# A change to a kernel

A Trainium2 kernel in raw Bass. Each change is traced through the code before it is run; then its result is given, and at the end why.

## The inputs

From the reference program:

~~~python
kernel_name = 'mk_decoder_postln_d2_seqx_r8_e2c3ec'
~~~

The reference program's inputs, by name, type and shape:

~~~text
x: float32 [8, 100, 128]
ctx_1024: float32 [8, 1444, 128]
L0_attn_in_proj_w: float32 [512, 128]
L0_attn_conv_w: float32 [256, 4]
L0_attn_conv_b: float32 [256]
L0_attn_x_proj_w: float32 [40, 256]
L0_attn_dt_proj_w: float32 [256, 8]
L0_attn_dt_proj_b: float32 [256]
L0_attn_A_log: float32 [256, 16]
L0_attn_D: float32 [256]
L0_attn_conv_wb: float32 [256, 4]
L0_attn_conv_bb: float32 [256]
L0_attn_x_proj_wb: float32 [40, 256]
L0_attn_dt_proj_wb: float32 [256, 8]
L0_attn_dt_proj_bb: float32 [256]
L0_attn_A_b_log: float32 [256, 16]
L0_attn_D_b: float32 [256]
L0_attn_out_proj_w: float32 [128, 256]
L0_xattn_Wq: float32 [128, 128]
L0_xattn_bq: float32 [128]
L0_xattn_Wk: float32 [128, 128]
L0_xattn_bk: float32 [128]
L0_xattn_Wv: float32 [128, 128]
L0_xattn_bv: float32 [128]
L0_xattn_Wo: float32 [128, 128]
L0_xattn_bo: float32 [128]
L0_ffn_w_freq_real: float32 [128, 128]
L0_ffn_w_freq_imag: float32 [128, 128]
L0_ffn_bias: float32 [128]
L1_attn_Wq: float32 [128, 128]
L1_attn_bq: float32 [128]
L1_attn_Wk: float32 [128, 32]
L1_attn_bk: float32 [32]
L1_attn_Wv: float32 [128, 32]
L1_attn_bv: float32 [32]
L1_attn_Wo: float32 [128, 128]
L1_attn_bo: float32 [128]
L1_xattn_Wq: float32 [128, 512]
L1_xattn_Wk: float32 [128, 512]
L1_xattn_Wv: float32 [128, 512]
L1_xattn_Wo: float32 [512, 128]
L1_xattn_bo: float32 [128]
L1_ffn_router_prob: float32 [4, 256, 4]
L1_ffn_norm_w: float32 [128]
L1_ffn_norm_b: float32 [128]
L1_ffn_q_w: float32 [128, 128]
L1_ffn_q_b: float32 [128]
L1_ffn_k_w: float32 [128, 128]
L1_ffn_k_b: float32 [128]
L1_ffn_v_w: float32 [128, 128]
L1_ffn_v_b: float32 [128]
L1_ffn_o_w: float32 [128, 128]
L1_ffn_o_b: float32 [128]
~~~

## The kernel

This version passes the check below. Parts that the changes do not touch are left out, as marked.

~~~python
from contextlib import ExitStack
import numpy as np
import concourse.bass as bass
from concourse import mybir
F32 = mybir.dt.float32
BF16 = mybir.dt.bfloat16
ALU = mybir.AluOpType
ACT = mybir.ActivationFunctionType
X_AXIS = mybir.AxisListType.X
D = 128
B, L = 8, 100
T = B * L
HT = T // 2
S = 1444
NST, DR, NC = 16, 8, 4
KT = 12
# ... lines 17 to 22 stand in the diff
TERMS = [(0, 0), (0, 1), (0, 2), (1, 0), (1, 1), (2, 0)]
def build(nc, a):
    with ExitStack() as ctx:
        def sb(name, shape, dt=F32):
            return ctx.enter_context(nc.sbuf_tensor(name, shape, dt))
        def sem(name):
            return ctx.enter_context(nc.semaphore(name))
        X_ = [sb("x_even", [128, T]), sb("x_odd", [128, T])]
        X = [x[:, :] for x in X_]
# ... lines 32 to 34 left out
        CT = [sb("ctxT0", [128, S]), sb("ctxT1", [128, S])]
        wts = {}
# ... lines 37 to 41 left out
        PS = ctx.enter_context(nc.psum_tensor("ps", [128, 8, 512], F32))
        def carve(at):
            pos = [at]
            def f32(n):
                pos[0] += n
                assert pos[0] <= ARENA_W, pos[0]
                return arena[:, pos[0] - n:pos[0]]
            def b16(n):
                return f32((n + 1) // 2).bitcast(BF16)
            return f32, b16
# ... lines 52 to 55 left out
        ld = {g: sem("ld_" + g) for g in LOADS}
        z_ready, mean_ready, cent_ready, sq_ready = sem("z_ready"), sem("mean_ready"), sem("cent_ready"), sem("sq_ready")
        var_ready, ln_ready, rstd_ready, x_ready = sem("var_ready"), sem("ln_ready"), sem("rstd_ready"), sem("x_ready")
        op_done = sem("op_done")
        out_stored = sem("out_stored")
        ctx_ld = [sem("ctx_loaded0"), sem("ctx_loaded1")]
        def pe_ln(n, src, ready, count):
            for j in range(2):
                nc.tensor.wait_ge(ready, count + j + 1)
# ... lines 65 to 68 left out
        def dve_ln(n, src, dst, ready):
            for j in range(2):
                nc.vector.wait_ge(mean_ready, 2 * (n - 1) + j + 1)
                nc.vector.tensor_tensor(half(CEN, j), half(src, j), PS[:, j, 0:HT], ALU.subtract).then_inc(cent_ready, 1)
            for j in range(2):
                nc.vector.wait_ge(rstd_ready, 2 * (n - 1) + j + 1)
                nc.vector.tensor_tensor(half(dst, j), half(CEN, j), half(SQ, j), ALU.mult).then_inc(ready, 1)
        def act_ln(k):
# ... lines 77 to 79 left out
            for j in range(2):
                nc.scalar.wait_ge(var_ready, 2 * (k - 1) + j + 1)
                nc.scalar.activation(half(SQ, j), PS[:, 2 + j, 0:HT], ACT.Ln, bias=wts["eps"][:, 0:1]).then_inc(ln_ready, 1)
# ... lines 83 to 93 left out
        def pe_x(k):
            nc.tensor.wait_ge(x_ready, 2 * k)
        f32, b16 = carve(0)
# ... lines 97 to 123 left out
        inproj, xp_ready, pads, sz_ready = sem("inproj"), sem("xp_ready"), sem("pads_zero"), sem("sz_ready")
        tap0, conv_dve, u_ready = sem("tap0"), sem("conv_dve"), sem("u_ready")
        xproj, bc_hi, bc_r1, bc_mid, bc_ready, dtr_ready = sem("xproj"), sem("bc_hi"), sem("bc_r1"), sem("bc_mid"), sem("bc_ready"), sem("dtr_ready")
        dtproj, sp_act, relu_ready, dt_ready, dtu_ready = sem("dtproj"), sem("sp_act"), sem("relu_ready"), sem("dt_ready"), sem("dtu_ready")
        sel_ready, aexp, aneg, diag_ready = sem("sel_ready"), sem("aexp"), sem("aneg"), sem("diag_ready")
        dec_zeroed, b_copied = sem("dec_zeroed"), sem("b_copied")
        dec_ready, win_ready, scanned, g_ready = sem("dec_ready"), sem("win_ready"), sem("scanned"), sem("g_ready")
        b_ready, c_ready, y_added, yz_ready = sem("b_bcast"), sem("c_bcast"), sem("y_added"), sem("yz_ready")
        def pe_mamba():
            nc.tensor.wait_ge(ld["mamba"], 16 * LOADS["mamba"])
            for e in range(4):
                for j in range(2):
                    m = nc.tensor.matmul(PS[:, 2 * e + j, 0:HT], wts["w_in"][:, e * 128:(e + 1) * 128], half(X[0], j), start=True, stop=True)
# ... lines 137 to 143 left out
                        m = nc.tensor.matmul(PS[:, 2 * d + j, 0:HT], wts["w_xp"][:, d, h, :], half(U[d][h], j), start=(h == 0), stop=(h == 1))
# ... lines 145 to 163 left out
            def bcast(bank, which, d, done):
                for j in range(2):
                    m = nc.tensor.matmul(PS[:, bank + j, 0:HT], which, BC[d][:, j * HT:(j + 1) * HT], start=True, stop=True)
                m.then_inc(done, 1)
            def sel(n, c):
                return SEL_FLAT[:, bass.ds(n * 128 + c * NST * 128, 128)] if not isinstance(n, int) else SEL[:, n + c * NST, :]
            def add_y(m_, h, last):
                nc.tensor.wait_ge(g_ready, 2 * m_ + h + 3)
                for j in range(2):
                    m = nc.tensor.matmul(PS[:, 4 + 2 * h + j, 0:HT], wts["ident"][:, :], half(G[h], j), start=False, stop=last, skip_group_check=True)
# ... lines 174 to 179 left out
            def state(n, d, ahead, after):
# ... lines 181 to 186 left out
                if after:
                    nc.tensor.wait_ge(g_ready, 2 * m_ + 4)
# ... lines 189 to 203 left out
        def tap(d, h, k):
            at = k if d == 0 else 2 * (NC - 1) - k
# ... lines 206 to 208 left out
        def act_mamba():
            nc.scalar.wait_ge(ld["mamba"], 16 * LOADS["mamba"])
# ... lines 211 to 220 left out
            for d in range(2):
                for h in range(2):
                    nc.scalar.activation(by_batch(CACC[d][h]), tap(d, h, 0), ACT.Identity,
                                         bias=wts["conv_b"][:, 2 * d + h:2 * d + h + 1], scale=wts["conv_w"][:, 4 * (2 * d + h):4 * (2 * d + h) + 1]).then_inc(tap0, 1)
            nc.scalar.activation(SEL, wts["sel32"][:, :].unsqueeze(2).broadcast_to([128, 2 * NST, 128]), ACT.Copy).then_inc(sel_ready, 1)
# ... lines 226 to 231 left out
            for d in range(2):
                nc.scalar.wait_ge(xproj, d + 1)
                nc.scalar.activation(two(BC[d]), PS[:, 2 * d:2 * d + 2, 0:HT], ACT.Copy).then_inc(bc_hi, 1)
                nc.scalar.activation(two(DTR[d])[32:32 + DR], PS[32:32 + DR, 2 * d:2 * d + 2, 0:HT], ACT.Copy).then_inc(dtr_ready, 1)
            for d in range(2):
                for h in range(2):
# ... lines 238 to 240 left out
                    nc.scalar.activation(two(v), PS[:, 4 + 2 * h:6 + 2 * h, 0:HT], ACT.Abs, bias=wts["dt_b"][:, n:n + 1]).then_inc(sp_act, 1)
# ... lines 242 to 244 left out
                    nc.scalar.activation(v, v, ACT.Ln, bias=wts["one"][:, 0:1]).then_inc(sp_act, 1)
            nc.scalar.wait_ge(aneg, 1)
            def copy_b(m_, k):
# ... lines 248 to 250 left out
                nc.scalar.activation(two(BSB[k]), PS[:, 0:2, 0:HT], ACT.Copy).then_inc(b_copied, 1)
            def decay(n, d, k, copy):
                m_ = n + d * NST
                cols = (1, L) if d == 0 else (0, L - 1)
                for h in range(2):
                    nc.scalar.wait_ge(scanned, 2 * m_ + h + 3)
                    nc.scalar.activation(by_batch(DEC[d][h])[:, :, cols[0]:cols[1]], by_batch(DT[d][h])[:, :, cols[0]:cols[1]], ACT.Exp,
                                         scale=ANEG[:, bass.ds(n + (2 * d + h) * NST, 1)]).then_inc(dec_ready, 1)
# ... lines 259 to 270 left out
        def pool_mamba():
            nc.gpsimd.wait_ge(dtu_ready, 4)
            for d in range(2):
                with nc.gpsimd.Fori(0, NST // 2) as pair:
                    for k in range(2):
                        m_ = pair * 2 + (k + d * NST)
                        nc.gpsimd.wait_ge(b_copied, m_ + 1)
                        for h in range(2):
                            nc.gpsimd.wait_ge(scanned, 2 * m_ + h + 1)
                            nc.gpsimd.tensor_tensor(WIN[k][h], DTU[d][h], BSB[k], ALU.mult).then_inc(win_ready, 1)
        def dve_mamba():
# ... lines 282 to 286 left out
            nc.vector.wait_ge(ld["mamba"], 16 * LOADS["mamba"])
            for d in range(2):
                for h in range(2):
                    nc.vector.tensor_scalar(DIAG[d][h], wts["ident"][:, :], wts["d_skip"][:, 2 * d + h:2 * d + h + 1], None, ALU.mult).then_inc(diag_ready, 1)
            for d in range(2):
                for h in range(2):
                    n = 2 * d + h
                    nc.vector.wait_ge(tap0, n + 1)
                    for k in range(1, NC):
# ... lines 296 to 298 left out
                        nc.vector.scalar_tensor_tensor(out=c, in0=tap(d, h, k), scalar=wts["conv_w"][:, 4 * n + k:4 * n + k + 1],
                                                       in1=c, op0=ALU.mult, op1=ALU.add).then_inc(conv_dve, 1)
            nc.vector.wait_ge(aexp, 1)
            nc.vector.tensor_scalar(ANEG, ANEG, -1.0, None, ALU.mult).then_inc(aneg, 1)
            for d in range(2):
# ... lines 304 to 307 left out
                nc.vector.tensor_tensor(two(R1)[64:128], PS[64:128, 2 * d:2 * d + 2, 0:HT], two(BC[d])[64:128], ALU.subtract).then_inc(bc_r1, 1)
# ... lines 309 to 311 left out
                nc.vector.tensor_tensor(BC[d][96:128], R1[96:128], BC[d][96:128], ALU.subtract).then_inc(bc_ready, 1)
            for d in range(2):
                for h in range(2):
# ... lines 315 to 321 left out
                    nc.vector.tensor_tensor(DTU[d][h], DT[d][h], U[d][h], ALU.mult).then_inc(dtu_ready, 1)
            for d in range(2):
                with nc.vector.Fori(0, NST // 2) as pair:
                    for k in range(2):
                        m_ = pair * 2 + (k + d * NST)
                        for h in range(2):
                            nc.vector.wait_ge(dec_ready, 2 * m_ + h + 1)
                            nc.vector.wait_ge(win_ready, 2 * m_ + h + 1)
                            nc.vector.wait_ge(g_ready, 2 * m_ + h + 1)
                            if d == 0:
                                i = nc.vector.tensor_tensor_scan(H[h], DEC[d][h], WIN[k][h], 0.0, ALU.mult, ALU.add)
                            else:
                                i = nc.vector.tensor_tensor_scan(H[h][:, ::-1], DEC[d][h][:, ::-1], WIN[k][h][:, ::-1], 0.0, ALU.mult, ALU.add)
                            i.then_inc(scanned, 1)
                        nc.vector.wait_ge(c_ready, m_ + 1)
                        for h in range(2):
                            nc.vector.wait_ge(y_added, 2 * m_ + h + 1)
                            nc.vector.wait_ge(scanned, 2 * m_ + h + 5)
                            nc.vector.tensor_tensor(two(G[h]), two(H[h]), PS[:, 2:4, 0:HT], ALU.mult).then_inc(g_ready, 1)
            nc.vector.wait_ge(y_added, 2 + 4 * NST)
            nc.vector.wait_ge(sz_ready, 2)
            for h in range(2):
                nc.vector.tensor_tensor(two(YZ[h]), two(SZ[h]), PS[:, 4 + 2 * h:6 + 2 * h, 0:HT], ALU.mult).then_inc(yz_ready, 1)
            dve_residual(1, None)
        f32, b16 = carve(0)
        KST = [b16(8 * S).rearrange("p (g n) -> p g n", g=8) for _ in range(2)]
# ... lines 348 to 365 stand in the diff
        PRO = 5
# ... lines 367 to 375 stand in the diff
        mx_mm, mx_read, mxc_ready, mt_mm = sem("mx_mm"), sem("mx_read"), sem("mxc_ready"), sem("mt_mm")
        den_mm, rd_ready, accn_ready = sem("den_mm"), sem("rd_ready"), sem("accn_ready")
        def job(name, b, more):
            bank, turn = JOBS[more][name]
            return bank, b * 4 + (PRO + 1 + turn)
# ... lines 381 to 387 stand in the diff
                    body(pair * 2 + u, u, 2)
            body(B - 2, 0, 1)
            body(B - 1, 1, 0)
        def waits(engine, *pairs):
            for _, n in pairs:
                if not isinstance(n, int):
                    engine.lower_val(n)
            for semaphore, n in pairs:
                engine.wait_ge(semaphore, n)
        def own_register(engine, value):
            if isinstance(value, int):
# ... lines 399 to 402 left out
        def loads_until(b, u, n):
            return (b - u) * (n // 2) + n
        def pe_k(c, u, bank, free):
            at, n = KC[c]
            nc.tensor.wait_ge(job_free[bank], free)
            nc.tensor.matmul(PS[:, 6 + bank, 0:n], wts["l0_wk"][:, :], CT[u][:, at:at + n], start=True, stop=True).then_inc(k_mm, 1)
        def pe_v(c, u, bank, free):
            nc.tensor.wait_ge(job_free[bank], free)
            for i in range(4):
                n = rows(4 * c + i)
                at = (4 * c + i) * 128
# ... lines 414 to 431 stand in the diff
            for j in range(2):
                nc.tensor.matmul(PS[:, 4 + j, 0:HT], wts["l0_wq"][:, :], half(X[1], j), start=True, stop=True).then_inc(q_mm, 1)
            n = 0
            for b in range(2):
                nc.tensor.wait_ge(ctx_ld[b], 16)
                for c in range(3):
                    pe_k(c, b, n % 2, n // 2 + 1)
                    n += 1
            for c in range(3):
# ... lines 441 to 449 stand in the diff
                nc.tensor.wait_ge(exp_done, b * UNITS + (4 * kt + 4 + 3))
                for p in range(8):
                    r, j = p // 4, p % 4
                    m = nc.tensor.matmul(PS[32 * j:32 * j + 32, 5, 2 * L * r:2 * L * (r + 1)], VA[u][:, kt, p, :], PT[kt % 2][:, p * 2 * L:(p + 1) * 2 * L],
                                         start=(kt == 0 and r == 0), stop=(kt == KT - 1), skip_group_check=True)
                m.then_inc(pt_free, 1)
            def body(b, u, more):
# ... lines 457 to 465 stand in the diff
                        for i in range(2):
                            p = 2 * g + i
                            m = nc.tensor.matmul(PS[0:n, unit % 3, i * 2 * L:(i + 1) * 2 * L], KST[u][0:97, p, kt * 128:kt * 128 + n], QS[u][0:97, p * 2 * L:(p + 1) * 2 * L],
                                                 start=(i == 0), stop=True, skip_group_check=True)
                        m.then_inc(unit_done, 1)
                        if more:
                            for _ in range(max_units(kt, g)):
                                pe_max(nxt, 1 - u, following)
# ... lines 474 to 476 left out
                    if more and kt in V_AT:
                        pe_v(V_AT.index(kt), 1 - u, *job(f"V{V_AT.index(kt)}", b, more))
                    if more == 2 and kt in K_AT:
                        if kt == K_AT[0]:
# ... lines 481 to 487 stand in the diff
                nc.tensor.wait_ge(job_free[bank], free)
                nc.tensor.matmul(PS[:, 6 + bank, 0:HT], wts["seld"][:, :], AS, start=True, stop=True).then_inc(den_mm, 1)
            steps(nc.tensor, body)
            pe_out(ACC0, wts["l0_wo"], accn_ready, B + 1, 4)
        def ctx_count(b, u):
            return loads_until(b, u, 16)
        def pe_out(acc, w, ready, count, n):
            nc.tensor.wait_ge(ready, count)
            for j in range(2):
# ... lines 497 to 510 stand in the diff
                nc.scalar.activation(half(QP[0], j), half(Q32, j), ACT.Copy).then_inc(q_hi, 1)
# ... lines 512 to 521 stand in the diff
                    nc.scalar.wait_ge(pt_free, b * KT + kt + 1)
                    for g in range(4):
                        unit = 4 * kt + g
# ... lines 525 to 536 stand in the diff
                nc.scalar.activation(RD, PS[:, 6 + bank, 0:HT], ACT.Ln).then_inc(job_free[bank], 1)
# ... lines 538 to 544 stand in the diff
            nc.gpsimd.wait_ge(job_free[bank], free + 1)
# ... lines 546 to 570 stand in the diff
        def dve_vev(c, u, b, bank):
            nc.vector.wait_ge(v_mm, b * 3 + c + 1)
            bias = wts["l0_bv"][:, :].rearrange("p (g n) -> p g n", g=8)
            last = c == 2
            for i in range(4):
                n = rows(4 * c + i)
# ... lines 577 to 590 stand in the diff
                nc.vector.wait_ge(q_mm, j + 1)
                nc.vector.tensor_scalar(half(Q32, j), PS[:, 4 + j, 0:HT], wts["l0_bq"][:, 0:1], DH0, ALU.add, ALU.mult).then_inc(q_cut, 1)
            nc.vector.wait_ge(q_hi, 2)
            nc.vector.wait_ge(q_cut, 2)
            nc.vector.tensor_tensor(QR, Q32, QP[0], ALU.subtract).then_inc(q_cut, 1)
            nc.vector.wait_ge(q_cut, 3)
# ... lines 597 to 615 stand in the diff
                    if more:
                        for g in range(4):
                            for _ in range(max_units(kt, g)):
                                dve_max(nxt, b + 1)
# ... lines 620 to 627 stand in the diff
            steps(nc.vector, body)
            dve_residual(2, wts["l0_bo"][:, 0:1])
        def sp_queries(dst, done, b):
            for t, (pq, _) in enumerate(TERMS):
                for s in range(2):
                    r0 = 16 * t + 8 * s
                    nc.sync.dma_start(dst[r0:r0 + 8, :].rearrange("d (p s q) -> d p s q", p=8, s=2)[:, :, s, :],
                                      a["q_parts"][pq].rearrange("(p s d) n -> s d p n", s=2, d=8)[s][:, :, bass.ds(b * L, L)]).then_inc(done, 16)
        def sp_kstore(c, kb, u, after=()):
            at, n = KC[c]
# ... lines 638 to 644 stand in the diff
            for t, (_, pk) in enumerate(TERMS):
                nc.sync.dma_start(KST[u][16 * t:16 * t + 16, :, at:at + n],
# ... lines 647 to 678 stand in the diff
                        sp_kload(c, b + 2, u)
                if more:
                    sp_mrow(b + 1, 1 - u, job("M", b, more))
                if more == 2:
                    sp_kstore(2, b + 2, u, [(unit_done, b * UNITS + UNITS)])
                    sp_kload(2, b + 2, u)
            steps(nc.sync, body)
        f32, _ = carve(STAGE5_HIGH + 6 * 1024)
        PT_F, QT_F, MIX = f32(128), f32(128), f32(128)
        ft_mm, ft_ev = sem("ft_mm"), sem("ft_ev")
# ... lines 689 to 707 left out
        SMALL_SEMS = {s: sem("small_" + s) for s in (
            "k_zero", "qk_mm", "v_mm", "q_ready", "k_ready", "va_zero", "va_one", "v_ready", "kb_loaded", "qb_loaded0", "qb_loaded1",
            "vb_loaded0", "vb_loaded1", "s_mm", "max_ready", "subtracted", "exp_done", "t_mm", "pt_ready", "pv_done", "as_ready",
# ... lines 711 to 743 left out
        def pe_small(q):
# ... lines 745 to 768 left out
            def body(b, u, more):
                for r in range(q.R):
                    i, par = b * q.R + r, (u * q.R + r) % 2
                    nc.tensor.wait_ge(s["exp_done"], q.before("exp_done") + i + 1)
                    nc.tensor.wait_ge(s["pt_ready"], q.before("pt_ready") + i + 1)
                    for h in range(8):
                        m = nc.tensor.transpose(PS[0:L, 4 + h // 4, h % 4 * L:(h % 4 + 1) * L], q.SS[par][0:L, h * L:(h + 1) * L], wts["ident"][0:L, 0:L])
# ... lines 776 to 785 left out
                    for g in range(groups):
                        j, c = g % 4, g // 4
                        at = (4 * r + g) * 32
# ... lines 789 to 801 left out
        def dve_small(q):
            s = q.s
            nc.vector.wait_ge(s["qk_mm"], q.before("qk_mm") + 1)
            nc.vector.tensor_scalar(two(q.QF), PS[:, 0:2, 0:HT], wts[q.w + "bq"][:, 0:1], q.scale, ALU.add, ALU.mult).then_inc(s["q_ready"], 1)
            nc.vector.memset(q.VA, 0.0).then_inc(s["va_zero"], 1)
            nc.vector.wait_ge(s["va_zero"], q.before("va_zero") + 1)
            nc.vector.memset(q.VA[:, :, :, 16:17], 1.0).then_inc(s["va_one"], 1)
            bias = wts[q.w + "bv"][0:L, :].rearrange("p (g n) -> p g n", g=8)
# ... lines 810 to 814 left out
            def maxima(i, par):
# ... lines 816 to 818 left out
                nc.vector.tensor_reduce(nm, sc, X_AXIS, ALU.max).then_inc(s["max_ready"], 1)
                nc.vector.wait_ge(s["max_ready"], q.before("max_ready") + i + 1)
                nc.vector.wait_ge(s["t_mm"], q.before("t_mm") + i + 1)
                nc.vector.tensor_tensor(q.SS[par][0:L, :].rearrange("p (j h n) -> p j h n", j=2, h=4), sc,
                                        nm.unsqueeze(3).broadcast_to([L, 2, 4, L]), ALU.subtract).then_inc(s["subtracted"], 1)
# ... lines 824 to 834 left out
        def act_small(q):
            s = q.s
            nc.scalar.wait_ge(s["qk_mm"], q.before("qk_mm") + 2)
            nc.scalar.activation(two(q.KF), PS[:, 2:4, 0:HT], ACT.Identity, bias=wts[q.w + "bk"][:, 0:1]).then_inc(s["k_ready"], 1)
            def expo(i, par):
                nc.scalar.wait_ge(s["subtracted"], q.before("subtracted") + i + 3)
                nc.scalar.activation(q.SS[par][0:L, :], q.SS[par][0:L, :], ACT.Exp).then_inc(s["exp_done"], 1)
            expo(0, 0)
            expo(1, 1)
            def body(b, u, more):
                for r in range(q.R):
# ... lines 846 to 848 left out
                    nc.scalar.activation(two(q.PT[par][0:L, :]), PS[0:L, 4:6, 0:HT], ACT.Copy).then_inc(s["pt_ready"], 1)
# ... lines 850 to 857 left out
        def pool_small(q):
            s = q.s
            nc.gpsimd.wait_ge(x_ready, q.arena_free)
            nc.gpsimd.memset(q.KB, 0.0).then_inc(s["k_zero"], 1)
            def body(b, u, more):
                for r in range(q.R):
                    i, par = b * q.R + r, (u * q.R + r) % 2
                    nc.gpsimd.wait_ge(s["rd_ready"], q.before("rd_ready") + i + 1)
                    nc.gpsimd.tensor_tensor(q.ACC[:, 2 * r:2 * r + 2, bass.ds(b * L, L)], q.AS[par].rearrange("p (c n) -> p c n", c=2),
                                            q.RD[par].rearrange("p (c n) -> p c n", c=2), ALU.mult).then_inc(s["acc_ready"], 1)
            steps_small(nc.gpsimd, q, body)
        def sp_small(q):
# ... lines 870 to 875 left out
            def queries(b, u):
                nc.sync.dma_start(q.QB[u], q.QF[:, bass.ds(b * L, L)]).then_inc(s[f"qb_loaded{u}"], 16)
            def values(b, u):
                nc.sync.dma_start(q.VB[u][0:L, :], q.VA_FLAT[0:L, bass.ds(b * 256, 256)]).then_inc(s[f"vb_loaded{u}"], 16)
# ... lines 880 to 893 left out
        f32, b16 = carve(0)
# ... lines 895 to 905 left out
        f32, _ = carve(STAGE5_HIGH)
# ... lines 907 to 915 left out
        unit5, exp5, pv5, ds5, den5, ln5, rd5, co5, init5, initp5 = (sem(n) for n in ("unit5", "exp5", "pv5", "ds5", "den5", "ln5", "rd5", "co5", "init5", "initp5"))
# ... lines 917 to 928 left out
        def pe_max5(unit, u, b):
            c, h = unit // 8, unit % 8
            at, n = KC[c]
# ... lines 932 to 935 left out
            nc.tensor.matmul(PS[0:L, 2 + unit % 2, 0:n], QH5[u][:, h * L:(h + 1) * L], CH[:, at:at + n], start=True, stop=True).then_inc(mx5_mm, 1)
        def pe_mt5(b):
            nc.tensor.wait_ge(mxc5, b + 1)
            nc.tensor.wait_ge(ln5, b if not isinstance(b, int) else max(b, 1))
            nc.tensor.transpose(PS[0:8, 6, 0:L], MXC5[0:L, 0:8], wts["ident"][0:L, 0:L]).then_inc(mt5_mm, 1)
# ... lines 941 to 991 left out
        def act_xattn5():
            for n in range(16):
                h, j = n // 2, n % 2
                nc.scalar.wait_ge(q5_mm, n + 1)
                nc.scalar.activation(QPJ.rearrange("p (b h n) -> p b h n", b=B, h=8)[:, 4 * j:4 * j + 4, h, :],
                                     PS[:, n % 4, 0:HT].rearrange("p (b n) -> p b n", b=4), ACT.Copy, scale=64.0 ** -0.5).then_inc(q5_ev, 1)
            def turned(b):
# ... lines 999 to 1001 left out
                nc.scalar.activation(MB5[0:8, :], PS[0:8, 6, 0:L], ACT.Copy).then_inc(mb5, 1)
# ... lines 1003 to 1020 left out
        def pool_xattn5():
            nc.gpsimd.wait_ge(x_ready, 8)
# ... lines 1023 to 1033 left out
        def dve_xattn5():
            nc.vector.wait_ge(x_ready, 8)
# ... lines 1036 to 1047 left out
            def maximum(unit, b):
                c, h = unit // 8, unit % 8
                nc.vector.wait_ge(mx5_mm, b * U5 + unit + 1)
                nc.vector.tensor_reduce(MX5[0:L, h, c:c + 1], PS[0:L, 2 + unit % 2, 0:KC[c][1]], X_AXIS, ALU.max).then_inc(mx5_read, 1)
            def maxc(b):
# ... lines 1053 to 1055 left out
                nc.vector.tensor_reduce(MXC5[0:L, 0:8], MX5[0:L, :, :], X_AXIS, ALU.max, negate=True).then_inc(mxc5, 1)
# ... lines 1057 to 1074 left out
        def sp_context(b, u):
            nc.sync.dma_start(QB5[u], QPJ[:, bass.ds(b * (8 * L), 8 * L)]).then_inc(qb5_ld[u], 16)
            nc.sync.dma_start(CT[u][:, :], a["ctx_t"][bass.ds(b, 1)].rearrange("b p n -> (b p) n")).then_inc(c5_ld[u], 16)
            flat = a["ctx"].rearrange("b s d -> (b s) d")
            nc.sync.dma_start(CN[u][:, 0:KT - 1, :], flat[bass.ds(b * S, 128 * (KT - 1)), :].rearrange("(t p) d -> p t d", p=128)).then_inc(cn_ld[u], 16)
            nc.sync.dma_start(CN[u][0:KLAST, KT - 1, :], flat[bass.ds(b * S + 128 * (KT - 1), KLAST), :]).then_inc(cn_ld[u], 16)
# ... lines 1081 to 1083 left out
        def sp_xattn5():
# ... lines 1085 to 1088 left out
            def body(b, u, more):
                if more:
                    waits(nc.sync, (unit5, b * U5 + 1), (pv5, b * KT + 2))
# ... lines 1092 to 1094 left out
        xn_core, xn_ready, x_twice = sem("xn_core"), sem("xn_ready"), sem("x_twice")
        XN = CT[0][:, 0:T]
        gqa = Small(4, None, 16, 8.0 ** -0.5, "g_", X[1], x_ready, 6)
        mha = Small(6, gqa, 8, 128.0 ** -0.5, "f_", XN, xn_ready, 4)
        for q in (gqa, mha):
            q.KB_FLAT = q.KB.rearrange("p b n -> p (b n)")
            q.VA_FLAT = q.VA.rearrange("p b g n -> p (b g n)")
        def by_expert(v, e):
            return v.rearrange("p (b e n) -> p b e n", e=4, n=L // 4)[:, :, e, :]
        def dve_expert_input():
            for e in range(4):
                if e == 0:
                    nc.vector.wait_ge(xn_core, 2)
                nc.vector.tensor_scalar(by_expert(XN, e), by_expert(CEN, e), wts["f_nw"][:, e:e + 1], wts["f_nb"][:, e:e + 1], ALU.mult, ALU.add).then_inc(xn_ready, 1)
# ... lines 1109 to 1116 left out
        def dve_twice_x():
            nc.vector.tensor_scalar(Z, X[1], 2.0, None, ALU.mult).then_inc(x_twice, 1)
# ... lines 1119 to 1121 left out
                nc.vector.wait_ge(op_done, 10 + j + 1)
                for e in range(4):
                    m = nc.vector.scalar_tensor_tensor(out=by_expert(half(Z, j), e), in0=by_expert(PS[:, 4 + j, 0:HT], e), scalar=wts["f_bo"][:, e:e + 1],
                                                       in1=by_expert(half(Z, j), e), op0=ALU.add, op1=ALU.add)
                m.then_inc(z_ready, 1)
# ... lines 1127 to 1133 stand in the diff
                sp.sem_inc(SMALL_SEMS[s], n)
            sp.dma_start(X[0], a["x_t"]).then_inc(ld["mamba"], 16)
            for g in ("mamba", "l0x", "late"):
                for n, (group, _) in W_RESIDENT.items():
                    if group == g:
                        sp.dma_start(wts[n][tuple(slice(None) for _ in wts[n].shape)], a[n]).then_inc(ld[g], 16)
                if g == "mamba":
                    for b in range(2):
                        sp_ctx(b, b)
            sp_xattn0()
            sp.wait_ge(x_ready, 4)
# ... lines 1145 to 1149 left out
            for j in range(2):
                sp.wait_ge(x_ready, 10 + j + 1)
# ... lines 1152 to 1154 left out
        def _(pe):
# ... lines 1156 to 1168 left out
            pe_ln(6, X[1], x_ready, 8)
# ... lines 1170 to 1173 left out
        def _(dve):
# ... lines 1175 to 1177 left out
            dve_ln(2, Z, X[0], x_ready)
            dve_fourier_matrix()
            dve_residual(3, wts["ft_b"][:, 0:1])
            dve_ln(3, Z, X[1], x_ready)
            dve_small(gqa)
            dve_residual(4, wts["g_bo"][:, 0:1])
            dve_ln(4, Z, X[0], x_ready)
            dve_products5()
            dve_xattn5()
            dve_ln(5, Z, X[1], x_ready)
# ... lines 1188 to 1192 left out
            dve_ln(7, Z, X[0], x_ready)
# ... lines 1194 to 1209 left out
            pool_mamba()
            pool_xattn0()
            pool_small(gqa)
            pool_xattn5()
            pool_small(mha)
# ... lines 1215 to 1221 stand in the diff
    "l0_wv": ("l0x", (128, 128)), "l0_bv": ("l0x", (128, 128)), "l0_wo": ("l0x", (128, 4, 128)), "l0_bo": ("l0x", (128, 1)),
    "ft_wr": ("late", (128, 128)), "ft_wi": ("late", (128, 128)), "ft_c": ("late", (128, 128)), "ft_s": ("late", (128, 128)),
    "ft_ns": ("late", (128, 128)), "ft_cd": ("late", (128, 128)), "ft_nsd": ("late", (128, 128)), "ft_b": ("late", (128, 1)),
    "g_wq": ("late", (128, 128)), "g_bq": ("late", (128, 1)), "g_wk": ("late", (128, 128)), "g_bk": ("late", (128, 1)),
# ... lines 1226 to 1231 left out
MAMBA_ONLY = ("w_in", "w_xp", "w_dt", "w_out")
LOADS = {g: sum(x[0] == g for x in W_RESIDENT.values()) + (g == "mamba") for g in ("mamba", "l0x", "late")}
def layout(i):
    import numpy as np
    f = np.float32
    g = {k: np.asarray(v) for k, v in i.items()}
# ... lines 1238 to 1242 left out
    o["ident"] = np.eye(128, dtype=f)
    o["ones_d"] = np.full((128, 128), 1.0 / D, f)
    o["ones"] = np.ones((128, 128), f)
    o["eps"] = np.full((128, 1), EPS, f)
    o["one"] = np.ones((128, 1), f)
    sel = np.zeros((128, 32), f)
# ... lines 1249 to 1254 stand in the diff
    o["seld"] = seld
    ang = 2 * np.pi * ((np.arange(D)[:, None] * np.arange(D)[None, :]) % D) / D
    c, s = np.cos(ang), np.sin(ang)
    o["ft_c"], o["ft_s"], o["ft_ns"], o["ft_cd"], o["ft_nsd"] = (v.astype(f) for v in (c, s, -s, c / D, -s / D))
    L0 = lambda n: g["L0_attn_" + n]
    o["w_in"] = L0("in_proj_w").T
    two_halves = lambda v, w: np.stack([v, w]).reshape(2, 2, 128, -1).transpose(2, 0, 1, 3)
    o["conv_w"] = two_halves(L0("conv_w"), L0("conv_wb")).reshape(128, 16)
    o["conv_b"] = two_halves(L0("conv_b"), L0("conv_bb")).reshape(128, 4)
# ... lines 1264 to 1266 left out
    w = np.zeros((128, 2, 2, 128), f)
    wd = np.zeros((128, 2, 256), f)
# ... lines 1269 to 1274 left out
    o["w_xp"], o["w_dt"] = w, wd
    o["w_out"] = L0("out_proj_w").T.reshape(2, 128, 128).transpose(1, 0, 2)
    def masked(wo, hd):
        n = 16 // hd
        r = np.zeros((128, 2 * n, 128), f)
# ... lines 1280 to 1286 left out
    o["l0_bq"], o["l0_bk"], o["l0_bo"] = col(X0("bq")), col(X0("bk")), col(X0("bo"))
    o["l0_bv"] = np.broadcast_to(X0("bv"), (128, 128))
# ... lines 1289 to 1315 left out
def kernel(**inputs):
# ... lines 1317 to 1322 left out
    a["k_parts"] = nc.dram_tensor("k_parts", (2, 3, 128, S), BF16, kind="Internal").ap()
    a["q_parts"] = nc.dram_tensor("q_parts", (3, 128, T), BF16, kind="Internal").ap()
# ... lines 1325 to 1327 left out
~~~

## The check

Each version is built for the chip and then run in the instruction-level simulator with its race detector on. The run must end, and the outputs must be finite and agree with the reference within bounds. A version can fail by a data race, a semaphore race, a deadlock, NaN or inf, wrong values, a read of memory that it has not written, or a refusal by the build. The simulator fills memory that was never written with NaN and refuses most reads of bytes that still belong to an earlier tile.

## Change 1, to the kernel above

~~~diff
--- before.py
+++ after.py
@@ -17,6 +17,7 @@
 KC = [(0, 512), (512, 512), (1024, 420)]
 KLAST = S - 128 * (KT - 1)
 EPS = 1e-5
+TWO_ONES = float(np.array([0x3F803F80], np.uint32).view(np.float32)[0])
 CHUNK = 512
 STAGE5_HIGH = 25000
 SHIFTED = 96
@@ -348,18 +349,24 @@
         VA = [f32(KT * 256).rearrange("p (t g n) -> p t g n", t=KT, g=8) for _ in range(2)]
         PT = [f32(16 * L) for _ in range(2)]
         K32, KR = f32(S), f32(S)
-        KP = [b16(S) for _ in range(3)]
+        KH = [b16(S) for _ in range(2)]
+        KP = [None, b16(S), b16(S)]
         QM = [b16(16 * L) for _ in range(2)]
         QS = [b16(16 * L) for _ in range(2)]
+        RUN = [f32(3 * 256).rearrange("p (c n) -> p c n", c=3) for _ in range(2)]
+        ONE_ROW = b16(S)
         Q32, QR = f32(T), f32(T)
         QP = [b16(T) for _ in range(3)]
         ACC0 = f32(4 * T).rearrange("p (i n) -> p i n", i=4)
         AS, RD = f32(HT), f32(HT)
-        MX, MXC = f32(16 * 3).rearrange("p (h c) -> p h c", c=3), f32(16)
-        MB = b16(L)
+        TILES = -(-16 * L // 128)
+        TLAST = 16 * L - 128 * (TILES - 1)
+        MXC = f32(TILES)
+        MB = b16(128)
         DH0 = 8.0 ** -0.5
         QDMA = 16 * 2 * len(TERMS)
         UNITS = 4 * KT
+        MAXU = 3 * TILES
         JOBS = {2: dict(V0=(0, 0), V1=(1, 0), V2=(0, 1), K0=(1, 1), K1=(0, 2), K2=(1, 2), M=(0, 3), D=(1, 3)),
                 1: dict(V0=(0, 0), V1=(1, 0), V2=(0, 1), M=(1, 1), D=(0, 2)),
                 0: dict(D=(1, -2))}
@@ -367,9 +374,10 @@
         V_AT, K_AT, M_AT, MAX_KT = (0, 1, 2), (3, 4, 5), 10, 10
         q_mm, q_cut, q_hi, qp_st, qs_zero = sem("q_mm"), sem("q_cut"), sem("q_hi"), sem("q_parts_stored"), sem("stack_zero")
         qs_ld, mrow_ld = sem("qs_loaded"), sem("mrow_loaded")
-        qm_ld = [sem("qm_loaded0"), sem("qm_loaded1")]
+        qm_ready, run_max, ones_ld = sem("qm_ready"), sem("run_max"), sem("ones_loaded")
         kp_st = [sem(f"kp_stored{c}") for c in range(3)]
         kst_ld = [[sem(f"kst_loaded{u}_{c}") for c in range(3)] for u in range(2)]
+        k_high, mxc_part, one_row = sem("k_high"), sem("mxc_part"), sem("one_row")
         k_mm, k_full, k_cut, v_mm, va_init = sem("k_mm"), sem("k_full"), sem("k_cut"), sem("v_mm"), sem("va_init")
         job_free = [sem("job_free0"), sem("job_free1")]
         unit_done, exp_done, pt_free, acc_free = sem("unit_done"), sem("exp_done"), sem("pt_free"), sem("acc_free")
@@ -381,7 +389,7 @@
         def rows(kt):
             return 128 if kt < KT - 1 else KLAST
         def max_units(kt, g):
-            return (1 if kt < MAX_KT else 0) + (1 if g == 3 and kt < UNITS - 4 * MAX_KT else 0)
+            return 1 if 4 * kt + g < MAXU and kt < MAX_KT else 0
         def steps(engine, body):
             with engine.Fori(0, B // 2 - 1) as pair:
                 for u in range(2):
@@ -414,18 +422,19 @@
                 m = nc.tensor.matmul(PS[0:n, 6 + bank, i * 128:i * 128 + 128], CT[u][:, at:at + n], wts["l0_wv"][:, :], start=True, stop=True)
             m.then_inc(v_mm, 1)
         def pe_max(unit, u, b):
-            c, h = unit // 16, unit % 16
+            t, c = unit // 3, unit % 3
             at, n = KC[c]
-            if h == 0:
-                nc.tensor.wait_ge(kst_ld[u][c], loads_until(b, u, 96))
+            m = 128 if t < TILES - 1 else TLAST
+            if unit < 3:
+                nc.tensor.wait_ge(k_high, b * 3 + c + 1)
             if unit == 0:
-                nc.tensor.wait_ge(qm_ld[u], loads_until(b, u, QDMA))
-            nc.tensor.wait_ge(mx_read, b * UNITS + unit + 1)
-            nc.tensor.matmul(PS[0:L, 3 + unit % 2, 0:n], QM[u][0:96, h * L:(h + 1) * L], KST[u][0:96, h // 2, at:at + n], start=True, stop=True).then_inc(mx_mm, 1)
-        def pe_mt(b, bank, free, count, ready, done):
-            nc.tensor.wait_ge(ready, b + 1)
+                nc.tensor.wait_ge(qm_ready, b + 1)
+            nc.tensor.wait_ge(mx_read, b * MAXU + unit + 1)
+            nc.tensor.matmul(PS[0:m, 3 + unit % 2, 0:n], QM[u][:, t * 128:t * 128 + m], KH[u][:, at:at + n], start=True, stop=True).then_inc(mx_mm, 1)
+        def pe_mt(b, bank, free):
+            nc.tensor.wait_ge(mxc_ready, b + 1)
             nc.tensor.wait_ge(job_free[bank], free)
-            nc.tensor.transpose(PS[0:count, 6 + bank, 0:L], MXC[0:L, 0:count], wts["ident"][0:L, 0:L]).then_inc(done, 1)
+            nc.tensor.transpose(PS[0:TILES, 6 + bank, 0:128], MXC, wts["ident"][:, :]).then_inc(mt_mm, 1)
         def pe_xattn0():
             pe_x(1)
             nc.tensor.wait_ge(ld["l0x"], 16 * LOADS["l0x"])
@@ -441,9 +450,10 @@
                 pe_v(c, 0, n % 2, n // 2 + 1)
                 n += 1
             nc.tensor.wait_ge(q_cut, 2)
-            for unit in range(UNITS):
+            for unit in range(MAXU):
                 pe_max(unit, 0, 0)
-            pe_mt(0, n % 2, n // 2 + 1, 16, mxc_ready, mt_mm)
+            pe_mt(0, n % 2, n // 2 + 1)
+            nc.tensor.wait_ge(ones_ld, 32)
             def pv(b, u, kt):
                 if kt == 0:
                     nc.tensor.wait_ge(acc_free, b + 1)
@@ -457,9 +467,11 @@
                 nxt = 0
                 following = own_register(nc.tensor, b + 1)
                 nc.tensor.wait_ge(qs_ld, b * QDMA + QDMA)
-                nc.tensor.wait_ge(mrow_ld, b * 16 + 16)
+                nc.tensor.wait_ge(mrow_ld, b * 32 + 32)
                 for kt in range(KT):
                     n = rows(kt)
+                    if kt % 4 == 0:
+                        nc.tensor.wait_ge(kst_ld[u][kt // 4], loads_until(b, u, 96))
                     for g in range(4):
                         unit = 4 * kt + g
                         nc.tensor.wait_ge(exp_done, b * UNITS + unit + 1)
@@ -481,7 +493,7 @@
                             nc.tensor.wait_ge(ctx_ld[u], ctx_count(b, u) + 16)
                         pe_k(K_AT.index(kt), u, *job(f"K{K_AT.index(kt)}", b, more))
                     if more and kt == M_AT:
-                        pe_mt(b + 1, *job("M", b, more), 16, mxc_ready, mt_mm)
+                        pe_mt(b + 1, *job("M", b, more))
                 pv(b, u, KT - 1)
                 bank, free = job("D", b, more)
                 nc.tensor.wait_ge(acc_free, b + 2)
@@ -497,14 +509,15 @@
                 for i in range(n):
                     m = nc.tensor.matmul(PS[:, 4 + j, 0:HT], w[:, i, :], acc[:, i, j * HT:(j + 1) * HT], start=(i == 0), stop=(i == n - 1))
                 m.then_inc(op_done, 1)
-        def act_kev(c, kb, bank, free):
+        def act_kev(c, kb, u, bank, free):
             at, n = KC[c]
             nc.scalar.wait_ge(k_mm, kb * 3 + c + 1)
             if not isinstance(kb, int) or kb > 0:
                 nc.scalar.wait_ge(kp_st[c], kb * 48)
                 nc.scalar.wait_ge(k_cut, kb * 9 - 9 + 3 * c + 3)
             nc.scalar.activation(K32[:, at:at + n], PS[:, 6 + bank, 0:n], ACT.Identity, bias=wts["l0_bk"][:, 0:1]).then_inc(k_full, 1)
-            nc.scalar.activation(KP[0][:, at:at + n], PS[:, 6 + bank, 0:n], ACT.Identity, bias=wts["l0_bk"][:, 0:1]).then_inc(job_free[bank], 1)
+            nc.scalar.activation(KH[u][:, at:at + n], PS[:, 6 + bank, 0:n], ACT.Identity, bias=wts["l0_bk"][:, 0:1]).then_inc(job_free[bank], 1)
+            nc.scalar.sem_inc(k_high, 1)
         def act_xattn0():
             for j in range(2):
                 nc.scalar.wait_ge(q_cut, j + 1)
@@ -512,10 +525,10 @@
             n = 0
             for b in range(2):
                 for c in range(3):
-                    act_kev(c, b, n % 2, 0)
+                    act_kev(c, b, b, n % 2, 0)
                     n += 1
             nc.scalar.wait_ge(mt_mm, 1)
-            nc.scalar.activation(MB[0:16, :], PS[0:16, 7, 0:L], ACT.Copy).then_inc(job_free[1], 1)
+            nc.scalar.activation(MB[0:TILES, :], PS[0:TILES, 7, 0:128], ACT.Copy).then_inc(job_free[1], 1)
             def body(b, u, more):
                 for kt in range(KT):
                     n = rows(kt)
@@ -525,12 +538,12 @@
                         nc.scalar.wait_ge(unit_done, b * UNITS + unit + 1)
                         nc.scalar.activation(PT[kt % 2][0:n, g * HT:(g + 1) * HT], PS[0:n, unit % 3, 0:HT], ACT.Exp).then_inc(exp_done, 1)
                     if more == 2 and kt in K_AT:
-                        act_kev(K_AT.index(kt), b + 2, *job(f"K{K_AT.index(kt)}", b, more))
+                        act_kev(K_AT.index(kt), b + 2, u, *job(f"K{K_AT.index(kt)}", b, more))
                     if more and kt == M_AT:
                         bank, free = job("M", b, more)
                         nc.scalar.wait_ge(mt_mm, b + 2)
-                        nc.scalar.wait_ge(mrow_ld, b * 16 + 16)
-                        nc.scalar.activation(MB[0:16, :], PS[0:16, 6 + bank, 0:L], ACT.Copy).then_inc(job_free[bank], 1)
+                        nc.scalar.wait_ge(mrow_ld, b * 32 + 32)
+                        nc.scalar.activation(MB[0:TILES, :], PS[0:TILES, 6 + bank, 0:128], ACT.Copy).then_inc(job_free[bank], 1)
                 bank, free = job("D", b, more)
                 nc.scalar.wait_ge(den_mm, b + 1)
                 nc.scalar.wait_ge(accn_ready, b + 1)
@@ -538,7 +551,7 @@
                 nc.scalar.wait_ge(job_free[bank], free + 1)
                 nc.scalar.activation(RD, RD, ACT.Exp, scale=-1.0).then_inc(rd_ready, 1)
             steps(nc.scalar, body)
-        def pool_kcut(c, kb, bank, free):
+        def pool_kcut(c, kb, u, bank, free):
             at, n = KC[c]
             sl = slice(at, at + n)
             nc.gpsimd.wait_ge(k_full, kb * 3 + c + 1)
@@ -546,25 +559,28 @@
             if not isinstance(kb, int) or kb > 0:
                 nc.gpsimd.wait_ge(kp_st[c], kb * 48)
                 nc.gpsimd.wait_ge(k_cut, kb * 9 - 9 + 3 * c + 3)
-            nc.gpsimd.tensor_tensor(KR[:, sl], K32[:, sl], KP[0][:, sl], ALU.subtract).then_inc(k_cut, 1)
-            nc.gpsimd.tensor_tensor(KP[1][:, sl], K32[:, sl], KP[0][:, sl], ALU.subtract).then_inc(k_cut, 1)
+            nc.gpsimd.tensor_tensor(KR[:, sl], K32[:, sl], KH[u][:, sl], ALU.subtract).then_inc(k_cut, 1)
+            nc.gpsimd.tensor_tensor(KP[1][:, sl], K32[:, sl], KH[u][:, sl], ALU.subtract).then_inc(k_cut, 1)
             nc.gpsimd.wait_ge(k_cut, kb * 9 + 3 * c + 2)
             nc.gpsimd.tensor_tensor(KP[2][:, sl], KR[:, sl], KP[1][:, sl], ALU.subtract).then_inc(k_cut, 1)
         def pool_xattn0():
-            nc.gpsimd.wait_ge(x_ready, 2)
-            for u in range(2):
-                nc.gpsimd.memset(QM[u][0:96, :].bitcast(F32), 0.0).then_inc(qs_zero, 1)
-            for u in range(2):
-                nc.gpsimd.memset(QS[u][0:96, :].bitcast(F32), 0.0).then_inc(qs_zero, 1)
+            def block_queries(b, u):
+                nc.gpsimd.tensor_tensor(QM[u].rearrange("p (h n) -> p h n", h=16), QP[0][:, bass.ds(b * L, L)].unsqueeze(1).broadcast_to([128, 16, L]),
+                                        wts["of_head"][:, :].unsqueeze(2).broadcast_to([128, 16, L]), ALU.mult).then_inc(qm_ready, 1)
+            nc.gpsimd.wait_ge(q_hi, 2)
+            block_queries(0, 0)
             n = 0
             for b in range(2):
                 for c in range(3):
-                    pool_kcut(c, b, n % 2, n // 2 + 1)
+                    pool_kcut(c, b, b, n % 2, n // 2 + 1)
                     n += 1
+            block_queries(1, 1)
             def body(b, u, more):
                 if more == 2:
+                    nc.gpsimd.wait_ge(mx_mm, b * MAXU + MAXU)
+                    block_queries(b + 2, u)
                     for c in range(3):
-                        pool_kcut(c, b + 2, *job(f"K{c}", b, more))
+                        pool_kcut(c, b + 2, u, *job(f"K{c}", b, more))
                 nc.gpsimd.wait_ge(rd_ready, b + 1)
                 nc.gpsimd.tensor_tensor(ACC0[:, :, bass.ds(b * L, L)], AS.rearrange("p (i n) -> p i n", i=4), RD.rearrange("p (i n) -> p i n", i=4), ALU.mult).then_inc(accn_ready, 1)
             steps(nc.gpsimd, body)
@@ -577,14 +593,22 @@
                 m = nc.vector.tensor_tensor(VA[u][0:n, 4 * c + i, :, 0:16], PS[0:n, 6 + bank, i * 128:i * 128 + 128].rearrange("p (g n) -> p g n", g=8), bias[0:n], ALU.add)
             m.then_inc(job_free[bank], 1)
         def dve_max(unit, b):
-            c, h = unit // 16, unit % 16
-            nc.vector.wait_ge(mx_mm, b * UNITS + unit + 1)
-            nc.vector.tensor_reduce(MX[0:L, h, c:c + 1], PS[0:L, 3 + unit % 2, 0:KC[c][1]], X_AXIS, ALU.max).then_inc(mx_read, 1)
-        def dve_maxc(b, m, count, units, read, turned, ready):
-            nc.vector.wait_ge(read, b * units + units + 2)
-            if not isinstance(b, int) or b > 0:
-                nc.vector.wait_ge(turned, b)
-            nc.vector.tensor_reduce(m, MX[0:L, 0:count, :], X_AXIS, ALU.max, negate=True).then_inc(ready, 1)
+            t, c = unit // 3, unit % 3
+            m, n = (128 if t < TILES - 1 else TLAST), KC[c][1] // 2
+            nc.vector.wait_ge(mx_mm, b * MAXU + unit + 1)
+            if c == 0:
+                nc.vector.wait_ge(mxc_part, b * TILES + t + 1)
+            nc.vector.tensor_tensor_scan(RUN[t % 2][0:m, c, 256 - n:256], PS[0:m, 3 + unit % 2, 0:n], PS[0:m, 3 + unit % 2, n:2 * n],
+                                         -3.0e38, ALU.max, ALU.max).then_inc(mx_read, 1)
+            if c == 2:
+                nc.vector.wait_ge(mx_read, b * MAXU + (unit + 3))
+                if t == 0:
+                    waits(nc.vector, *turned_before(b))
+                nc.vector.tensor_reduce(MXC[0:m, t:t + 1], RUN[t % 2][0:m, :, 255], X_AXIS, ALU.max, negate=True).then_inc(mxc_part, 1)
+                if t == TILES - 1:
+                    nc.vector.sem_inc(mxc_ready, 1)
+        def turned_before(b):
+            return [(mt_mm, b)] if not isinstance(b, int) or b > 0 else []
         def dve_xattn0():
             nc.vector.wait_ge(ld["l0x"], 16 * LOADS["l0x"])
             for j in range(2):
@@ -597,19 +621,22 @@
             nc.vector.tensor_copy(QP[1], QR).then_inc(q_cut, 1)
             nc.vector.wait_ge(q_cut, 4)
             nc.vector.tensor_tensor(QP[2], QR, QP[1], ALU.subtract).then_inc(q_cut, 1)
-            for u in range(2):
-                nc.vector.memset(KST[u][96:97, :, :], 1.0).then_inc(va_init, 1)
-                nc.vector.memset(VA[u], 0.0).then_inc(va_init, 1)
-            nc.vector.wait_ge(va_init, 4)
+            nc.vector.memset(ONE_ROW[0:1, :].bitcast(F32), TWO_ONES).then_inc(one_row, 1)
+            nc.vector.memset(MXC, 0.0).then_inc(va_init, 1)
+            nc.vector.memset(QS[0][0:96, :].bitcast(F32), 0.0).then_inc(qs_zero, 1)
+            nc.vector.memset(VA[0], 0.0).then_inc(va_init, 1)
+            nc.vector.memset(QS[1][0:96, :].bitcast(F32), 0.0).then_inc(qs_zero, 1)
+            nc.vector.wait_ge(va_init, 2)
+            for unit in range(MAXU):
+                dve_max(unit, 0)
+            nc.vector.memset(VA[1], 0.0).then_inc(va_init, 1)
+            nc.vector.wait_ge(va_init, 3)
             for u in range(2):
                 nc.vector.memset(VA[u][:, 0:KT - 1, :, 16:17], 1.0).then_inc(va_init, 1)
                 nc.vector.memset(VA[u][0:KLAST, KT - 1, :, 16:17], 1.0).then_inc(va_init, 1)
-            nc.vector.wait_ge(va_init, 8)
+            nc.vector.wait_ge(va_init, 7)
             for c in range(3):
                 dve_vev(c, 0, 0, c % 2)
-            for unit in range(UNITS):
-                dve_max(unit, 0)
-            dve_maxc(0, MXC[0:L, 0:16], 16, UNITS, mx_read, mt_mm, mxc_ready)
             def body(b, u, more):
                 nxt = 0
                 for kt in range(KT):
@@ -620,8 +647,6 @@
                                 nxt += 1
                         if kt in V_AT:
                             dve_vev(V_AT.index(kt), 1 - u, b + 1, job(f"V{V_AT.index(kt)}", b, more)[0])
-                        if kt == MAX_KT - 1:
-                            dve_maxc(b + 1, MXC[0:L, 0:16], 16, UNITS, mx_read, mt_mm, mxc_ready)
                 nc.vector.wait_ge(pt_free, b * KT + (KT + 2))
                 nc.vector.wait_ge(accn_ready, b + 1)
                 nc.vector.tensor_copy(AS, PS[:, 5, 0:HT]).then_inc(acc_free, 1)
@@ -638,7 +663,7 @@
             again = [(kst_ld[u][c], loads_until(kb, u, 96) - 96)] if not isinstance(kb, int) or kb > 1 else []
             waits(nc.sync, *after, (k_cut, kb * 9 + 3 * c + 3), *again)
             for i in range(3):
-                nc.sync.dma_start(a["k_parts"][u, i, :, at:at + n], KP[i][:, at:at + n]).then_inc(kp_st[c], 16)
+                nc.sync.dma_start(a["k_parts"][u, i, :, at:at + n], (KP[i] if i else KH[u])[:, at:at + n]).then_inc(kp_st[c], 16)
         def sp_kload(c, kb, u):
             at, n = KC[c]
             nc.sync.wait_ge(kp_st[c], kb * 48 + 48)
@@ -647,32 +672,33 @@
                                   a["k_parts"][u, pk, :, at:at + n].rearrange("(p i) n -> i p n", i=16)).then_inc(kst_ld[u][c], 16)
         def sp_mrow(b, u, free):
             nc.sync.wait_ge(job_free[free[0]], free[1] + 1)
-            nc.sync.dma_start(QS[u][96:97, :], MB[0:16, :]).then_inc(mrow_ld, 16)
+            nc.sync.dma_start(QS[u][96:97, 0:128 * (TILES - 1)], MB[0:TILES - 1, :]).then_inc(mrow_ld, 16)
+            nc.sync.dma_start(QS[u][96:97, 128 * (TILES - 1):16 * L], MB[TILES - 1:TILES, 0:TLAST]).then_inc(mrow_ld, 16)
         def sp_ctx(b, u):
             nc.sync.dma_start(CT[u][:, :], a["ctx_t"][bass.ds(b, 1)].rearrange("b p n -> (b p) n")).then_inc(ctx_ld[u], 16)
         def sp_xattn0():
             nc.sync.wait_ge(x_ready, 2)
+            nc.sync.wait_ge(one_row, 1)
+            for u in range(2):
+                nc.sync.dma_start(KST[u][96:97, :, :], ONE_ROW[0:1, :].unsqueeze(1).broadcast_to([1, 8, S])).then_inc(ones_ld, 16)
+            nc.sync.wait_ge(q_cut, 5)
+            for i in range(3):
+                nc.sync.dma_start(a["q_parts"][i], QP[i]).then_inc(qp_st, 16)
+            nc.sync.wait_ge(qp_st, 48)
+            nc.sync.wait_ge(qs_zero, 2)
+            sp_queries(QS[0], qs_ld, 0)
             for b in range(2):
                 for c in range(3):
                     sp_kstore(c, b, b)
                     sp_kload(c, b, b)
-            nc.sync.wait_ge(q_cut, 5)
-            for i in range(3):
-                nc.sync.dma_start(a["q_parts"][i], QP[i]).then_inc(qp_st, 16)
-            nc.sync.wait_ge(qp_st, 48)
-            nc.sync.wait_ge(qs_zero, 4)
-            sp_queries(QM[0], qm_ld[0], 0)
-            sp_queries(QS[0], qs_ld, 0)
-            sp_queries(QM[1], qm_ld[1], 1)
-            sp_mrow(0, 0, (1, 5))
+                if b == 0:
+                    sp_mrow(0, 0, (1, 5))
             def body(b, u, more):
                 if more:
                     nc.sync.wait_ge(unit_done, b * UNITS + 1)
+                    if more == 2:
+                        sp_ctx(b + 2, u)
                     sp_queries(QS[1 - u], qs_ld, b + 1)
-                if more == 2:
-                    nc.sync.wait_ge(mx_mm, b * UNITS + (UNITS + 1))
-                    sp_queries(QM[u], qm_ld[u], b + 2)
-                    sp_ctx(b + 2, u)
                 for c in range(2):
                     if more == 2:
                         sp_kstore(c, b + 2, u, [(unit_done, b * UNITS + 16 * (c + 1))])
@@ -1127,7 +1153,7 @@
         block = ctx.enter_context(nc.Block())
         @block.sync
         def _(sp):
-            for s, n in [(scanned, 4), (g_ready, 2), (exp_done, 3), (pt_free, 2), (acc_free, 1), (mx_read, 2), (accn_ready, 1), (job_free[0], 1), (job_free[1], 1),
+            for s, n in [(scanned, 4), (g_ready, 2), (exp_done, 3), (pt_free, 2), (acc_free, 1), (mx_read, 2), (mxc_part, 2), (accn_ready, 1), (job_free[0], 1), (job_free[1], 1),
                          (exp5, 2), (pv5, 2), (ds5, 2), (mx5_read, 2), (co5, 1), (ln5, 1), (den5, 1)]:
                 sp.sem_inc(s, n)
             for s, n in SMALL_CREDITS.items():
@@ -1215,7 +1241,7 @@
 W_RESIDENT = {
     "ident": ("mamba", (128, 128)), "ones_d": ("mamba", (128, 128)), "ones": ("mamba", (128, 128)), "seld": ("mamba", (128, 128)),
     "eps": ("mamba", (128, 1)), "one": ("mamba", (128, 1)), "sel32": ("mamba", (128, 32)),
-    "w_in": ("mamba", (128, 512)), "conv_w": ("mamba", (128, 16)), "conv_b": ("mamba", (128, 4)), "w_xp": ("mamba", (128, 2, 2, 128)),
+    "of_head": ("mamba", (128, 16)), "w_in": ("mamba", (128, 512)), "conv_w": ("mamba", (128, 16)), "conv_b": ("mamba", (128, 4)), "w_xp": ("mamba", (128, 2, 2, 128)),
     "w_dt": ("mamba", (128, 2, 256)), "dt_b": ("mamba", (128, 4)), "a_log": ("mamba", (128, 64)), "d_skip": ("mamba", (128, 4)),
     "w_out": ("mamba", (128, 2, 128)),
     "l0_wq": ("l0x", (128, 128)), "l0_bq": ("l0x", (128, 1)), "l0_wk": ("l0x", (128, 128)), "l0_bk": ("l0x", (128, 1)),
@@ -1249,6 +1275,7 @@
     for r in (0, 64, 96):
         sel[r:r + 32] = np.eye(32, dtype=f)
     o["sel32"] = sel
+    o["of_head"] = np.repeat(np.eye(16, dtype=f), 8, axis=0)
     seld = np.zeros((128, 128), f)
     for j in range(4):
         seld[32 * j + 16, 32 * j:32 * j + 32] = 1.0
~~~

### Trace

1. Hunks in order.
 - Constants: `TWO_ONES`.
 - Arena: `KH` x2, `KP=[None,..]`, `RUN`, `ONE_ROW`, `TILES`, `TLAST`, `MXC`, `MB`, `MAXU`; `MX` goes.
 - Semaphores: `qm_ready`, `run_max`, `ones_ld`, `k_high`, `mxc_part`, `one_row` added; `qm_ld` removed.
 - `max_units`: one unit per (kt,g) while below `MAXU`.
 - PE: `pe_max` uses `QM`/`KH`, banks 3 and 4; `pe_mt` transposes all of `MXC`; the prologue runs `MAXU` units and waits `ones_ld`; the body waits `mrow_ld` by 32 and `kst_ld` at every fourth kt.
 - ACT: `act_kev` writes `KH[u]` and does `sem_inc(k_high, 1)`; `MB` becomes `TILES` rows.
 - Pool: `pool_kcut` reads `KH[u]`; `block_queries` builds `QM`; its memsets go.
 - DVE: `dve_max` scans into `RUN` and reduces into `MXC`; the prologue order of memsets, `dve_max` and `dve_vev` changes.
 - SP: sources, two-part `mrow`, ones row by DMA, query order.
 - Credit `mxc_part` 2; new weight `of_head`.

2. Sizes. 16*L = 1600, `TILES` = 13, `TLAST` = 1600-1536 = 64, `MAXU` = 39. `max_units` for kt 0..9 gives slots 0..39, and `4*kt+g < 39` keeps 39 of them, the last at kt=9, g=2. This matches `MAXU`, and `M_AT` = 10 comes after it.

3. Is the scan legal and complete? Halves are 512/2 = 256 and 420/2 = 210; `RUN[..., c, 256-n:256]` puts the last result at index 255, which `RUN[t % 2][0:m, :, 255]` reads. Both tensor inputs are in PSUM: `PS[0:m, 3 + unit % 2, 0:n]` and `PS[0:m, 3 + unit % 2, n:2 * n]`. The Trainium skill's PSUM page says a VectorE instruction may take at most one tensor input from PSUM and that a second is read as zeros. On silicon that is a fault: the maximum would lose half the keys. A maximum with zeros still leaves a finite shift, so the simulator's result is uncertain. It is kept as a secondary candidate.

4. `ONE_ROW`: S = 1444 bf16 is 722 words, filled with 0x3F803F80, two bf16 ones. `sp_xattn0` waits `one_row` 1, and two DMAs raise `ones_ld` to 32, on which the PE waits before `pv` and the bodies. The row has a writer before its first read.

5. Is `nc.scalar.sem_inc(k_high, 1)` a completion signal? It is a separate instruction behind the activation, and the skill's PSUM page says an increment on a sequencer instruction can fire while the earlier work is in flight. Which other wait covers `KH`? In the prologue `pe_v(0..)` waits `job_free[0] >= 4` and `job_free[1] >= 4`, reached only when all six K activations have completed. In a middle body, M (0,3) waits for K1's release and D (1,3) for K2's, both before the next body's `pe_max`. K0 at (1,1) is covered by K2's own wait. The read of `KH` is closed by those.

6. `nc.vector.sem_inc(mxc_ready, 1)` follows the last `tensor_reduce` into `MXC`. In a middle body `pe_mt` waits `mxc_ready` and `job_free[0]` at K1's release, which ACT gives. Neither carries completion of column 12 of `MXC`. That is a possible race in the loop, if execution reaches it.

7. Now the prologue order. The job counter on the PE runs n = 0..5 for `pe_k`, 6..8 for `pe_v`, 9 for `pe_mt`. Each waits `job_free[n % 2] >= n // 2 + 1`, with credit 1 on each bank from the sync block.
 - Bank 0: n=0 needs 1, and `act_kev` gives 2; n=2 needs 2, gives 3; n=4 needs 3, gives 4; n=6, `pe_v(0)`, needs 4; n=8, `pe_v(2)`, needs 5.
 - Bank 1: n=1,3,5 take it from 1 to 4; n=7, `pe_v(1)`, needs 4.

8. Are the K jobs themselves able to finish? `act_kev` for kb=1 waits `kp_st[c] >= 48`, given by SP's three stores of kb=0, and `k_cut >= 3*c+3` from Pool. SP first waits `one_row`, `q_cut` 5, `qp_st` 48 and `qs_zero` 2. DVE gives `one_row` and both `qs_zero` counts before its first `dve_max`; `q_cut` 5 comes earlier still. `sp_mrow(0, 0, (1, 5))` stands after all three kb=0 stores, so it does not hold those back. Pool waits `q_hi` 2 and then cuts. Six K activations therefore complete, leaving `job_free` at 4 and 4.

9. Who gives the fifth count on bank 0? The V job's only release is in `dve_vev`: `m.then_inc(job_free[bank], 1)` with c=0, bank 0. The Pool line `nc.gpsimd.wait_ge(job_free[bank], free + 1)` only waits. ACT's next increment after its six K jobs is the `MB` copy, on bank 1, and it needs `mt_mm` 1.

10. Where does DVE reach `dve_vev(0, 0, 0, 0)`? The new order is: memsets, `wait_ge(va_init, 2)`, `for unit in range(MAXU): dve_max(unit, 0)`, `memset(VA[1])`, the `va_init` waits 3 and 7, then `for c in range(3): dve_vev(c, 0, 0, c % 2)`. `va_init` 2 is met by the `MXC` and `VA[0]` memsets. `dve_max(0, 0)` then waits `mx_mm >= 1`.

11. Who raises `mx_mm`? Only `pe_max`, and the PE issues `for unit in range(MAXU): pe_max(unit, 0, 0)` after the loop of three `pe_v` calls and `wait_ge(q_cut, 2)`. In that loop `pe_v(2)` opens with `nc.tensor.wait_ge(job_free[bank], free)`, which is `job_free[0] >= 5`. The value is 4.

12. Can the wait be met another way? The PE stands at `job_free[0] >= 5`, needing `dve_vev(0)`. DVE stands at `mx_mm >= 1`, needing `pe_max(0)`, which is behind `pe_v(2)` in the PE's stream. Each engine runs its own stream, so neither can pass its wait. The removed order had `dve_vev` before the `dve_max` loop: `pe_v(0)` was drained, count 5 arrived and `pe_v(2)` went on. That protection left with the reordering. The cycle holds on every schedule, for b=0, before any body.

13. Remaining places. `block_queries(0, 0)` waits `q_hi` 2 and writes `QM[0]`; the PE waits `qm_ready` 1. In a body, `QM[u]` is rewritten after `mx_mm >= b*39+39`, which covers the units of batch b. `mxc_part` credit 2: t=0 needs 1, t=2 needs 3, given by t=0's reduce, so `RUN` reuse is ordered. `mrow_ld` 32 per batch matches two DMAs.

14. Weighing. The circular wait between the PE (`job_free[0] >= 5`) and DVE (`mx_mm >= 1`) is certain, and it comes before any `MXC` race or scan value matters. A build refusal of the two PSUM inputs would come sooner but is less sure; the loop's `sem_inc(mxc_ready, 1)` race is never reached. The forecast is a deadlock in the cross-attention prologue.

Verdict before the run: it deadlocks (chance of passing: 3 in 100).

### Result

The version was refused by the build.

~~~text
AssertionError: tensor_tensor_scan: data0 and data1 cannot both be in PSUM
  line 1199, in build: @block.vector
  line 1203, in _: dve_xattn0()
  line 631, in dve_xattn0: dve_max(unit, 0)
  line 601, in dve_max: nc.vector.tensor_tensor_scan(RUN[t % 2][0:m, c, 256 - n:256], PS[0:m, 3 + unit % 2, 0:n], PS[0:m, 3 + unit % 2, n:2 * n],
~~~

## Trying a fix

Step 3 found the refusal: data0 and data1 of the scan at line 601 are both `PS` slices. One `tensor_reduce` over the whole chunk reads PSUM once. Steps 10 to 12 and 6 name what waits behind it, `dve_vev` order and `mxc_ready`; both are mended too.

~~~diff
--- before.py
+++ after.py
@@ -599,6 +599,5 @@
             if c == 0:
                 nc.vector.wait_ge(mxc_part, b * TILES + t + 1)
-            nc.vector.tensor_tensor_scan(RUN[t % 2][0:m, c, 256 - n:256], PS[0:m, 3 + unit % 2, 0:n], PS[0:m, 3 + unit % 2, n:2 * n],
-                                         -3.0e38, ALU.max, ALU.max).then_inc(mx_read, 1)
+            nc.vector.tensor_reduce(RUN[t % 2][0:m, c, 255:256], PS[0:m, 3 + unit % 2, 0:2 * n], X_AXIS, ALU.max).then_inc(mx_read, 1)
             if c == 2:
                 nc.vector.wait_ge(mx_read, b * MAXU + (unit + 3))
@@ -607,4 +606,5 @@
                 nc.vector.tensor_reduce(MXC[0:m, t:t + 1], RUN[t % 2][0:m, :, 255], X_AXIS, ALU.max, negate=True).then_inc(mxc_part, 1)
                 if t == TILES - 1:
+                    nc.vector.wait_ge(mxc_part, b * TILES + (TILES + 2))
                     nc.vector.sem_inc(mxc_ready, 1)
         def turned_before(b):
@@ -628,6 +628,4 @@
             nc.vector.memset(QS[1][0:96, :].bitcast(F32), 0.0).then_inc(qs_zero, 1)
             nc.vector.wait_ge(va_init, 2)
-            for unit in range(MAXU):
-                dve_max(unit, 0)
             nc.vector.memset(VA[1], 0.0).then_inc(va_init, 1)
             nc.vector.wait_ge(va_init, 3)
@@ -638,4 +636,6 @@
             for c in range(3):
                 dve_vev(c, 0, 0, c % 2)
+            for unit in range(MAXU):
+                dve_max(unit, 0)
             def body(b, u, more):
                 nxt = 0
~~~

The reduce still fills index 255, and `mx_read` keeps its count. With `dve_vev` first, `job_free[0]` reaches 5 before `dve_max` waits on the PE. The added `mxc_part` wait asks for 2 + 13 per batch, exactly what the credit and reduces give, and also orders reuse of `RUN[0]`. No space is added. What remains is a fault in the ones row by DMA, in `k_high`, or in parts not yet built. Chance of passing: 77 in 100.

The patched version passed the check.

The run confirms that the reduce, the added wait and the move of the `dve_max` loop pass together; whether the wait and the move were needed was not tested apart, and the patched version was not run on a chip. The patch cures the fault: one PSUM operand is left. It gives up the scan, leaving all of `RUN` but index 255 unused, and the prologue maxima ahead of `VA[1]`. `nc.scalar.sem_inc(k_high, 1)` stays detached, covered by step 5's `job_free` waits.

## Why change 1 failed

The rule that decides the case is the builder's: the two data operands of a scan cannot both be in PSUM. The PSUM page of the Trainium skill has the wider one, that a VectorE instruction may take at most one tensor input from PSUM. The kernel before the change used a `tensor_reduce` with a single PSUM input, so nothing was refused there.

The scans in `dve_mamba` read `DEC` and `WIN` and write `H`, with no `PS` operand.

On a chip. The build refuses this version, so no program exists and nothing reaches a chip.

The trace in hindsight. Step 3 found the pair and the rule, not the refusal that the try credits it with, and went wrong by asking what the simulator would compute: "so the simulator's result is uncertain". Step 14 called a refusal "less sure" than the deadlock. The unchecked assumption was that an illegal operand pair might get through the build. Both operands are printed as `PS` slices, and a build refusal comes before any wait runs. The ranking should have put it first.

The deadlock of steps 9 to 12 recounts correctly, though no run showed it: the refusal came first. In the patched version `dve_vev` stands before the maxima again, so `pe_v(2)` gets its count. Step 6's `sem_inc(mxc_ready, 1)` is still a separate instruction, but the `mxc_part` wait in front of it holds it until all 13 reduces of the batch have completed. Step 13 went too far in "so `RUN` reuse is ordered": its `mxc_part` count shows that within a batch only. Tile 12 and tile 0 of the next batch both use `RUN[0]`, and the count that tile 0 asks for is already reached with tile 11's reduce; the patch's wait covers tile 12's reduce too.

To carry over. When a VectorE instruction takes two tensor inputs, as after this rewrite of a reduction, check the memory of each first: a scan with both data operands in PSUM is refused by the build here. Rank an operand fault that the build refuses ahead of any deadlock of the run, since the build comes first.
